# A change to a kernel

A Trainium2 kernel in raw Bass. Each change is traced through the code before it is run; then its result is given, and at the end why.

## The inputs

From the reference program:

~~~python
kernel_name = 'mk_conv_seq_d2_conv_nchw1024_r2_0e93b4'
~~~

The reference program's inputs, by name, type and shape:

~~~text
x: float32 [16, 512, 32, 32]
L0_conv_w1: float32 [32, 64, 144]
L0_conv_b1: float32 [2048]
L0_conv_w2: float32 [32, 16, 64]
L0_conv_b2: float32 [512]
L1_conv_theta_w: float32 [128, 512]
L1_conv_theta_b: float32 [128]
L1_conv_phi_w: float32 [128, 512]
L1_conv_phi_b: float32 [128]
L1_conv_g_w: float32 [128, 512]
L1_conv_g_b: float32 [128]
L1_conv_w_w: float32 [512, 128]
L1_conv_w_b: float32 [512]
L1_conv_bn_gamma: float32 [512]
L1_conv_bn_beta: float32 [512]
L1_conv_bn_mean: float32 [512]
L1_conv_bn_var: float32 [512]
~~~

## The kernel

This version passes the check below. Parts that the changes do not touch are left out, as marked.

~~~python
import concourse.bass as bass
from concourse import mybir
from contextlib import ExitStack
F32 = mybir.dt.float32
F32R = mybir.dt.float32r
ALU = mybir.AluOpType
ACT = mybir.ActivationFunctionType
AX = mybir.AxisListType
P = 128
BATCH, CHANNELS, SIDE = 16, 512, 32
PIXELS = SIDE * SIDE
PITCH = SIDE + 2
PADDED = PITCH * PITCH
BLOCKS = CHANNELS // P
HALF = PIXELS // 2
HALF_ROWS = SIDE // 2
HIDDEN, MODEL_CH, WINDOW = 64, 16, 144
MODELS = 32
GROUPS = BLOCKS
PAIRS = 4
SLOTS = 2 * GROUPS
GROUP_CHUNKS = 9
SHIFTS = [(0, 0)] + [(r, c) for r in (-1, 0, 1) for c in (-1, 0, 1) if (r, c) != (0, 0)]
QBLOCKS = PIXELS // P
QUARTER = 2 * P
QUARTERS = PIXELS // QUARTER
BN_EPS = 1e-5
def conv_attention(nc, x, w1_rows, w2_t, proj_t, ww, per_channel, out):
    with ExitStack() as ctx:
        def sb(name, shape, dt=F32):
            return ctx.enter_context(nc.sbuf_tensor(name, shape, dt))
        def sem(name):
            return ctx.enter_context(nc.semaphore(name))
        xp = sb("xp", [P, BLOCKS, PADDED])
        xp_hi = sb("xp_hi", [P, BLOCKS, PADDED], F32R)
        xp_lo = sb("xp_lo", [P, BLOCKS, PADDED], F32R)
# ... lines 37 to 42 left out
        w_mid_hi = sb("w_mid_hi", [P, GROUPS, PAIRS, P], F32R)
        w_mid_lo = sb("w_mid_lo", [P, GROUPS, PAIRS, P], F32R)
        w2s = sb("w2s", [P, GROUPS * PAIRS, 2 * MODEL_CH])
        wp_hi = sb("wp_hi", [P, 3, BLOCKS, P], F32R)
        wp_lo = sb("wp_lo", [P, 3, BLOCKS, P], F32R)
        ww_hi = sb("ww_hi", [P, CHANNELS], F32R)
        ww_lo = sb("ww_lo", [P, CHANNELS], F32R)
# ... lines 50 to 53 left out
        probs = sb("probs", [P, 2, PIXELS])
# ... lines 55 to 58 left out
        ident = sb("ident", [P, P])
# ... lines 60 to 64 left out
        bn_a = sb("bn_a", [P, BLOCKS])
        bn_b = sb("bn_b", [P, BLOCKS])
        neg_max = sb("neg_max", [P, 2])
        row_sum = sb("row_sum", [P, 2])
        row_inv = sb("row_inv", [P, 2])
        hidden_halves = hidden[:, :, :].rearrange("p q n -> p (q n)").rearrange("p (s n) -> p s n", s=2)
        stage = [probs[:, 0, :], probs[:, 1, :], hidden_halves[:, 0, :], hidden_halves[:, 0, :]]
        g_t = hidden_halves[:, 1, :]
        mid_raw = x1[:, 0:2, :].rearrange("p k n -> p (k n)").rearrange("p (g q m) -> p g q m", g=GROUPS, q=PAIRS)
        wp_raw = x1[:, 2:4, :].rearrange("p k n -> p (k n)")[:, 0:3 * BLOCKS * P].rearrange(
            "p (w k o) -> p w k o", w=3, k=BLOCKS)
        ww_raw = x1[:, 3, PIXELS - BLOCKS * P:PIXELS].rearrange("p (k o) -> p k o", k=BLOCKS)
        ps = ctx.enter_context(nc.psum_tensor("ps", [P, 8, HALF], F32))
        BANK_T, BANK_Y, BANK_Z = 4, 6, 7
        score_banks = [ps[:, 0:2, :], ps[:, 2:4, :]]
        def padded(t, k):
            return t[:, k, :].rearrange("p (h w) -> p h w", w=PITCH)
        def shifted(t, chunk, half):
            dr, dc = SHIFTS[chunk // BLOCKS]
            r0 = 1 + dr + HALF_ROWS * half
            return padded(t, chunk % BLOCKS)[:, r0:r0 + HALF_ROWS, 1 + dc:1 + dc + SIDE]
        def inside(t, k):
            return padded(t, k)[:, 1:1 + SIDE, 1:1 + SIDE]
        w_mid_loaded = sem("w_mid_loaded")
        w_l0_loaded = sem("w_l0_loaded")
        w_l1_loaded = sem("w_l1_loaded")
        borders_zero = sem("borders_zero")
        weights_zero = sem("weights_zero")
        ident_zero = sem("ident_zero")
        ident_ready = sem("ident_ready")
        w_mid_rounded = sem("w_mid_rounded")
        w_mid_split = sem("w_mid_split")
        wp_rounded = sem("wp_rounded")
# ... lines 98 to 102 left out
        ww_transposed = sem("ww_transposed")
        ww_rounded = sem("ww_rounded")
        ww_split = sem("ww_split")
        x_loaded = [sem("x_loaded_0"), sem("x_loaded_1"), sem("x_loaded_23")]
        xp_copied = sem("xp_copied")
        xp_rounded = sem("xp_rounded")
        xp_split = sem("xp_split")
        hidden_summed = sem("hidden_summed")
        hidden_ready = sem("hidden_ready")
        dx_summed = sem("dx_summed")
# ... lines 113 to 116 left out
        proj_biased = sem("proj_biased")
        tp_split = sem("tp_split")
        scored = sem("scored")
        max_found = sem("max_found")
        exp_done = sem("exp_done")
# ... lines 122 to 130 left out
        out_added = sem("out_added")
        stored = [sem("stored_0"), sem("stored_1")]
        TH, PH, G = 0, 1, 2
        T_PER = 2 * (QBLOCKS + 1)
        block = ctx.enter_context(nc.Block())
        @block.sync
        def _(sp):
            def load_x(n, k):
                sp.dma_start(stage[k], x[n, k * P:(k + 1) * P, :]).then_inc(x_loaded[min(k, 2)], 16)
            def load_first_blocks(n):
                sp.wait_ge(transposed, (n - 1) * T_PER)
                load_x(n, 0)
                load_x(n, 1)
# ... lines 144 to 147 left out
            def batch(n, has_next, has_second):
                if has_next:
                    sp.wait_ge(dx_summed, n * SLOTS + SLOTS)
                    load_x(n + 1, 2)
                    sp.wait_ge(xp_copied, (n + 1) * BLOCKS + 3)
                    load_x(n + 1, 3)
                for j in range(QUARTERS):
                    store_quarter(n, j)
                if has_second:
                    load_first_blocks(n + 2)
            load_x(0, 0)
            load_x(0, 1)
            load_x(0, 2)
            rows = w1_rows.rearrange("(g r) d -> r g d", g=GROUPS)
            sp.wait_ge(weights_zero, 1)
            for q in range(PAIRS):
                at, cut = 2 * P * q, 32 * q + 16
                sp.dma_start(mid_raw[0:cut, :, q, 0:HIDDEN], rows[at + P:at + P + cut]).then_inc(w_mid_loaded, 16)
                sp.dma_start(mid_raw[cut:P, :, q, HIDDEN:P], rows[at + P + cut:at + 2 * P]).then_inc(w_mid_loaded, 16)
            sp.wait_ge(xp_copied, 3)
            load_x(0, 3)
            for q in range(PAIRS):
                at = 2 * P * q
                sp.dma_start(w_first[32 * q:P, :, q, :], rows[at + 32 * q:at + P]).then_inc(w_l0_loaded, 16)
                sp.dma_start(w_last[0:32 * q + 32, :, q, :],
                             rows[at + 2 * P:at + 2 * P + 32 * q + 32]).then_inc(w_l0_loaded, 16)
# ... lines 174 to 189 left out
        W_MID_DMAS, W_L0_DMAS, W_L1_DMAS = 2 * PAIRS, 2 * PAIRS + 3, 4
        @block.tensor
        def _(pe):
            mm = nc.tensor.matmul
            def hidden_mid(n, s, q):
                half, grp = divmod(s, GROUPS)
                chunk = GROUP_CHUNKS * grp + 2 * q + 1
                if s > 0:
                    pe.wait_ge(hidden_ready, (n * SLOTS + s - 1) * PAIRS + q + 1)
                if s == 0 and q == 0:
                    pe.wait_ge(xp_split, n * BLOCKS + BLOCKS)
                mid_hi, mid_lo = w_mid_hi[:, grp, q, :], w_mid_lo[:, grp, q, :]
                for i, (w, image) in enumerate(((mid_hi, xp_hi), (mid_hi, xp_lo), (mid_lo, xp_hi))):
                    mm(ps[:, q, :], w, shifted(image, chunk, half), start=(i == 0), stop=False, skip_group_check=True)
            def hidden_ends(n, s, q):
                half, grp = divmod(s, GROUPS)
                chunk = GROUP_CHUNKS * grp + 2 * q
                mm(ps[0:HIDDEN, q, :], w_first[:, grp, q, :], shifted(xp, chunk, half), start=False, stop=True,
                   skip_group_check=True)
                mm(ps[HIDDEN:P, q, :], w_last[:, grp, q, :], shifted(xp, chunk + 2, half), start=False, stop=True,
                   skip_group_check=True).then_inc(hidden_summed, 1)
            def dx(n, s):
                pe.wait_ge(hidden_ready, n * SLOTS * PAIRS + (s + 1) * PAIRS)
                if s > 0:
                    pe.wait_ge(x1_ready, n * SLOTS + s)
                elif not (isinstance(n, int) and n == 0):
                    pe.wait_ge(out_added, n * 8)
                for q in range(PAIRS):
                    last = mm(ps[32 * q:32 * q + 32, BANK_Z, :], w2s[:, (s % GROUPS) * PAIRS + q, :],
                              hidden[:, q, :], start=True, stop=True)
                last.then_inc(dx_summed, 1)
            def project(n, half, w):
                bank = ps[:, BANK_T + (half * 3 + w) % 2, :]
                if w == TH:
                    pe.wait_ge(x1_split, n * SLOTS + GROUPS * (half + 1))
                step = half * 3 + w
                if step == 2 or step == 3:
                    pe.wait_ge(tp_split, n * 4 + step - 1)
                elif step == 4:
                    pe.wait_ge(proj_biased, n * 6 + 3)
                elif step == 5:
                    pe.wait_ge(tp_split, n * 4 + 3)
                cols = slice(half * HALF, (half + 1) * HALF)
                for k in range(BLOCKS):
                    mm(bank, wp_hi[:, w, k, :], x1_hi[:, k, cols], start=(k == 0), stop=False)
                    mm(bank, wp_hi[:, w, k, :], x1_lo[:, k, cols], start=False, stop=False)
                    last = mm(bank, wp_lo[:, w, k, :], x1_hi[:, k, cols], start=False, stop=(k == BLOCKS - 1))
                last.then_inc(projected, 1)
            def scores(n, i):
                if i == 0:
                    pe.wait_ge(tp_split, n * 4 + 4)
                if i >= 2:
                    pe.wait_ge(exp_done, n * QBLOCKS + i - 1)
                rows = slice(i * P, (i + 1) * P)
                for half in range(2):
                    bank, cols = ps[:, 2 * (i % 2) + half, :], slice(half * HALF, (half + 1) * HALF)
                    mm(bank, tp_hi[:, TH, rows], tp_hi[:, PH, cols], start=True, stop=False)
                    mm(bank, tp_hi[:, TH, rows], tp_lo[:, PH, cols], start=False, stop=False)
                    last = mm(bank, tp_lo[:, TH, rows], tp_hi[:, PH, cols], start=False, stop=True)
                last.then_inc(scored, 1)
            def transpose(n, tau):
                for u in range(2):
                    if tau == 0:
                        pe.wait_ge(proj_biased, n * 6 + 6)
                        src = g_t
                        if u == 0:
                            pe.wait_ge(tp_split, n * 4 + 4)
                    else:
                        if u == 0:
                            pe.wait_ge(normalized, n * QBLOCKS + tau)
                        pe.wait_ge(t_split, n * T_PER + 2 * (tau - 1) + u + 1)
                        src = probs[:, (tau - 1) % 2, :]
                    for v in range(4):
                        c = (4 * u + v) * P
                        last = nc.tensor.transpose(ps[:, BANK_T + u, v * P:(v + 1) * P], src[:, c:c + P], ident[:, :])
                    last.then_inc(transposed, 1)
# ... lines 266 to 276 left out
            def output(n, j, v):
                if v == 0:
                    pe.wait_ge(y_split, n * QUARTERS + j + 1)
                if j > 0 or v > 0:
                    pe.wait_ge(out_added, n * 8 + 2 * j + v)
                for e in range(2):
                    c = slice((2 * v + e) * P, (2 * v + e + 1) * P)
                    bank = ps[:, BANK_Z, e * QUARTER:(e + 1) * QUARTER]
                    mm(bank, ww_hi[:, c], y_hi[:, :], start=True, stop=False)
                    mm(bank, ww_hi[:, c], y_lo[:, :], start=False, stop=False)
                    last = mm(bank, ww_lo[:, c], y_hi[:, :], start=False, stop=True)
                last.then_inc(z_summed, 1)
            def image_slots(n, first_slot):
                for s in range(first_slot, SLOTS):
                    for q in range(PAIRS):
                        hidden_mid(n, s, q)
                    hidden_ends(n, s, 0)
                    dx(n, s - 1)
                    for q in range(1, PAIRS):
                        hidden_ends(n, s, q)
            def batch(n, has_next):
                project(n, 0, TH)
                dx(n, SLOTS - 1)
                project(n, 0, PH)
                project(n, 0, G)
                project(n, 1, TH)
                project(n, 1, PH)
                scores(n, 0)
                project(n, 1, G)
                scores(n, 1)
# ... lines 307 to 336 left out
                output(n, QUARTERS - 1, 0)
                output(n, QUARTERS - 1, 1)
                if has_next:
                    image_slots(n + 1, 1)
            pe.wait_ge(ident_ready, 1)
            pe.wait_ge(w_mid_split, 1)
            pe.wait_ge(w_l0_loaded, 16 * W_L0_DMAS)
            for q in range(PAIRS):
                hidden_mid(0, 0, q)
            for q in range(PAIRS):
                hidden_ends(0, 0, q)
            pe.wait_ge(ww_scaled, BLOCKS)
            for k in range(BLOCKS):
                last = nc.tensor.transpose(ps[:, BANK_T, k * P:(k + 1) * P], ww_raw[:, k, :], ident[:, :])
            last.then_inc(ww_transposed, 1)
            image_slots(0, 1)
            pe.wait_ge(wp_split, 1)
            pe.wait_ge(ww_split, 1)
            with pe.Fori(0, BATCH - 1) as n:
                batch(n, True)
            batch(BATCH - 1, False)
        @block.scalar
        def _(act):
            activation = nc.scalar.activation
            def relu(n, s, q):
                act.wait_ge(hidden_summed, n * SLOTS * PAIRS + s * PAIRS + q + 1)
                if q == 0 and s > 0:
                    act.wait_ge(dx_summed, n * SLOTS + s)
                grp = s % GROUPS
                activation(hidden[:, q, :], ps[:, q, :], ACT.Relu,
                           bias=b1s[:, grp * PAIRS + q:grp * PAIRS + q + 1]).then_inc(hidden_ready, 1)
            def round_x1(n, s):
                half, grp = divmod(s, GROUPS)
                act.wait_ge(x1_ready, n * SLOTS + s + 1)
                cols = slice(half * HALF, (half + 1) * HALF)
                nc.scalar.copy(x1_hi[:, grp, cols], x1[:, grp, cols]).then_inc(x1_rounded, 1)
            def bias_projection(n, half, w):
                step = half * 3 + w
                act.wait_ge(projected, n * 6 + step + 1)
                cols = slice(half * HALF, (half + 1) * HALF)
                if step == G:
                    act.wait_ge(dx_summed, n * SLOTS + SLOTS)
                dst = g_t[:, cols] if w == G else tp_hi[:, w, cols]
                activation(dst, ps[:, BANK_T + step % 2, :], ACT.Identity,
                           bias=pbs[:, w:w + 1]).then_inc(proj_biased, 1)
            def exp_rows(n, i):
                act.wait_ge(max_found, n * QBLOCKS + i + 1)
                if i < 2:
                    act.wait_ge(xp_copied, last_x_copied(n, i))
                else:
                    act.wait_ge(transposed, n * T_PER + 2 * i)
                activation(probs[:, i % 2, :], score_banks[i % 2], ACT.Exp, bias=neg_max[:, i % 2:i % 2 + 1],
                           accum_out=row_sum[:, i % 2:i % 2 + 1]).then_inc(exp_done, 1)
            def last_x_copied(n, i):
                return (n + 1) * BLOCKS + i + 1 if not (isinstance(n, int) and n == BATCH - 1) else BATCH * BLOCKS
            def round_transposed(n, tau):
                for u in range(2):
                    act.wait_ge(transposed, n * T_PER + 2 * tau + u + 1)
                    src = ps[:, BANK_T + u, :].rearrange("p (m n) -> p m n", m=4)
                    if tau == 0:
                        dst = g_hi[:, 4 * u:4 * u + 4, :]
                    else:
                        if u == 0 and tau >= 3 and tau % 2 == 1:
                            act.wait_ge(y_summed, n * QUARTERS + (tau - 1) // 2)
                        c = (tau - 1) % 2 * P
                        dst = pt_hi[:, 4 * u:4 * u + 4, c:c + P]
                    nc.scalar.copy(dst, src).then_inc(t_rounded, 1)
            def round_y(n, j):
                act.wait_ge(y_summed, n * QUARTERS + j + 1)
                if j > 0:
                    act.wait_ge(z_summed, n * 8 + 2 * j)
                nc.scalar.copy(y_hi[:, :], ps[:, BANK_Y, 0:QUARTER]).then_inc(y_rounded, 1)
            def round_image(n, k):
                act.wait_ge(xp_copied, n * BLOCKS + k + 1)
                nc.scalar.copy(xp_hi[:, k, :], xp[:, k, :]).then_inc(xp_rounded, 1)
            def image_slots(n, first_slot):
                for s in range(first_slot, SLOTS):
                    relu(n, s, 0)
                    round_x1(n, s - 1)
                    for q in range(1, PAIRS):
                        relu(n, s, q)
            def batch(n, has_next):
                bias_projection(n, 0, TH)
                round_x1(n, SLOTS - 1)
                if has_next:
                    round_image(n + 1, 0)
                bias_projection(n, 0, PH)
                if has_next:
                    round_image(n + 1, 1)
                bias_projection(n, 0, G)
                bias_projection(n, 1, TH)
                bias_projection(n, 1, PH)
                if has_next:
                    round_image(n + 1, 2)
                bias_projection(n, 1, G)
                exp_rows(n, 0)
                exp_rows(n, 1)
                round_transposed(n, 0)
                for i in range(QBLOCKS):
                    j = i // 2
                    if i % 2 == 0 and j > 0:
                        round_y(n, j - 1)
                    round_transposed(n, i + 1)
                    if i + 2 < QBLOCKS:
                        exp_rows(n, i + 2)
                    if has_next and i == 0:
                        round_image(n + 1, 3)
                if has_next:
                    relu(n + 1, 0, 0)
                    relu(n + 1, 0, 1)
                round_y(n, QUARTERS - 1)
                if has_next:
                    relu(n + 1, 0, 2)
                    relu(n + 1, 0, 3)
                    image_slots(n + 1, 1)
            act.wait_ge(w_mid_loaded, 16 * W_MID_DMAS)
            nc.scalar.copy(w_mid_hi[:, :, :, :], mid_raw).then_inc(w_mid_rounded, 1)
            for k in range(BLOCKS):
                round_image(0, k)
            act.wait_ge(w_l1_loaded, 16 * W_L1_DMAS)
            nc.scalar.copy(wp_hi[:, :, :, :], wp_raw).then_inc(wp_rounded, 1)
            act.wait_ge(w_l0_loaded, 16 * W_L0_DMAS)
            for q in range(PAIRS):
                relu(0, 0, q)
            act.wait_ge(var_ready, 1)
            nc.scalar.sqrt(bn_b[:, :], bn_a[:, :]).then_inc(std_ready, 1)
            act.wait_ge(ww_transposed, 1)
            nc.scalar.copy(ww_hi[:, :], ps[:, BANK_T, :]).then_inc(ww_rounded, 1)
            image_slots(0, 1)
            nc.scalar.preload_act_table(ACT.Exp)
            with act.Fori(0, BATCH - 1) as n:
                batch(n, True)
            batch(BATCH - 1, False)
        @block.vector
        def _(dve):
            stt = nc.vector.scalar_tensor_tensor
            def sum_x1(n, s):
                half, grp = divmod(s, GROUPS)
                dve.wait_ge(dx_summed, n * SLOTS + s + 1)
                image = inside(xp, grp)[:, half * HALF_ROWS:(half + 1) * HALF_ROWS, :]
                stt(out=x1[:, grp, half * HALF:(half + 1) * HALF].rearrange("p (h w) -> p h w", w=SIDE),
                    in0=ps[:, BANK_Z, :].rearrange("p (h w) -> p h w", w=SIDE), scalar=b2s[:, grp:grp + 1],
                    in1=image, op0=ALU.add, op1=ALU.add).then_inc(x1_ready, 1)
            def split_x1(n, s):
                half, grp = divmod(s, GROUPS)
                cols = slice(half * HALF, (half + 1) * HALF)
                dve.wait_ge(x1_rounded, n * SLOTS + s + 1)
                nc.vector.tensor_tensor(x1_lo[:, grp, cols], x1[:, grp, cols], x1_hi[:, grp, cols].bitcast(F32),
                                        ALU.subtract).then_inc(x1_split, 1)
            def split_projection(n, half, w):
                step = half * 3 + w
                dve.wait_ge(proj_biased, n * 6 + step + 1)
                cols = slice(half * HALF, (half + 1) * HALF)
                stt(out=tp_lo[:, w, cols], in0=ps[:, BANK_T + step % 2, :], scalar=pbs[:, w:w + 1],
                    in1=tp_hi[:, w, cols].bitcast(F32), op0=ALU.add, op1=ALU.subtract).then_inc(tp_split, 1)
            def copy_image(n, k):
                dve.wait_ge(x_loaded[min(k, 2)], (n + 1) * 16 if k < 2 else (n * 2 + k - 1) * 16)
                nc.vector.tensor_copy(inside(xp, k), stage[k].rearrange("p (h w) -> p h w", w=SIDE)
                                      ).then_inc(xp_copied, 1)
            def find_max(n, i):
                dve.wait_ge(scored, n * QBLOCKS + i + 1)
                nc.vector.tensor_reduce(neg_max[:, i % 2:i % 2 + 1], score_banks[i % 2], op=ALU.max, axis=AX.XY,
                                        negate=True).then_inc(max_found, 1)
            def invert_sum(n, i):
                e = slice(i % 2, i % 2 + 1)
                dve.wait_ge(exp_done, n * QBLOCKS + i + 1)
                nc.vector.reciprocal(row_inv[:, e], row_sum[:, e]).then_inc(inv_done, 1)
            def split_transposed(n, tau):
                for u in range(2):
                    dve.wait_ge(t_rounded, n * T_PER + 2 * tau + u + 1)
                    src = ps[:, BANK_T + u, :].rearrange("p (m n) -> p m n", m=4)
                    if tau == 0:
                        hi, lo = (t[:, 4 * u:4 * u + 4, :] for t in (g_hi, g_lo))
                    else:
                        c = (tau - 1) % 2 * P
                        hi, lo = (t[:, 4 * u:4 * u + 4, c:c + P] for t in (pt_hi, pt_lo))
                    nc.vector.tensor_tensor(lo, src, hi.bitcast(F32), ALU.subtract).then_inc(t_split, 1)
# ... lines 514 to 517 left out
            def add_out(n, j, v):
                dve.wait_ge(z_summed, n * 8 + 2 * j + v + 1)
                for e in range(2):
                    k = 2 * v + e
                    place = x1[:, k, j * QUARTER:(j + 1) * QUARTER]
                    last = stt(out=place, in0=ps[:, BANK_Z, e * QUARTER:(e + 1) * QUARTER],
                               scalar=shift[:, k:k + 1], in1=place, op0=ALU.add, op1=ALU.add)
                last.then_inc(out_added, 1)
            def batch(n, has_next):
# ... lines 527 to 532 left out
                split_projection(n, 0, PH)
                if has_next:
                    copy_image(n + 1, 1)
                split_projection(n, 1, TH)
                split_projection(n, 1, PH)
                if has_next:
                    copy_image(n + 1, 2)
                find_max(n, 0)
                find_max(n, 1)
                invert_sum(n, 0)
                split_transposed(n, 0)
                for i in range(QBLOCKS):
                    j = i // 2
# ... lines 546 to 553 left out
                    split_transposed(n, i + 1)
                    if i % 2 == 1 and j > 0:
                        add_out(n, j - 1, 1)
                    if has_next and i == 0:
                        copy_image(n + 1, 3)
                split_y(n, QUARTERS - 1)
                add_out(n, QUARTERS - 1, 0)
                add_out(n, QUARTERS - 1, 1)
# ... lines 562 to 567 left out
                    for s in range(GROUPS, SLOTS - 1):
                        sum_x1(n + 1, s)
                        split_x1(n + 1, s)
            nc.vector.memset(mid_raw, 0.0)
            nc.vector.memset(w_first[:, :, :, :], 0.0)
            nc.vector.memset(w_last[:, :, :, :], 0.0)
            nc.vector.memset(w2s[:, :, :], 0.0).then_inc(weights_zero, 1)
            dve.wait_ge(borders_zero, 1)
            copy_image(0, 0)
            copy_image(0, 1)
            dve.wait_ge(w_mid_rounded, 1)
            nc.vector.tensor_tensor(w_mid_lo[:, :, :, :], mid_raw, w_mid_hi[:, :, :, :].bitcast(F32),
                                    ALU.subtract).then_inc(w_mid_split, 1)
            copy_image(0, 2)
            copy_image(0, 3)
            dve.wait_ge(wp_rounded, 1)
            nc.vector.tensor_tensor(wp_lo[:, :, :, :], wp_raw, wp_hi[:, :, :, :].bitcast(F32),
                                    ALU.subtract).then_inc(wp_split, 1)
            steps = [0]
            def chain(instruction):
                steps[0] += 1
                instruction.then_inc(bn_step, 1)
                dve.wait_ge(bn_step, steps[0])
            WB, GAMMA, BETA, MEAN, VAR = range(5)
# ... lines 592 to 604 left out
            chain(tt(shift[:, :], shift[:, :], bn[:, BETA, :], ALU.add))
            for k in range(BLOCKS):
                ts(ww_raw[:, k, :], ww_raw[:, k, :], inv[:, k:k + 1], None, ALU.mult).then_inc(ww_scaled, 1)
            dve.wait_ge(ww_rounded, 1)
            tt(ww_lo[:, :], ps[:, BANK_T, :], ww_hi[:, :].bitcast(F32), ALU.subtract).then_inc(ww_split, 1)
            for s in range(SLOTS - 1):
                sum_x1(0, s)
                split_x1(0, s)
            with dve.Fori(0, BATCH - 1) as n:
# ... lines 614 to 616 left out
        def _(pool):
            def normalize(n, i):
                pool.wait_ge(inv_done, n * QBLOCKS + i + 1)
                rows = probs[:, i % 2, :]
                nc.gpsimd.tensor_tensor(rows, rows, row_inv[:, i % 2:i % 2 + 1].to_broadcast([P, PIXELS]),
                                        ALU.mult).then_inc(normalized, 1)
            def split_image(n, k):
                pool.wait_ge(xp_rounded, n * BLOCKS + k + 1)
                nc.gpsimd.tensor_tensor(xp_lo[:, k, :], xp[:, k, :], xp_hi[:, k, :].bitcast(F32),
                                        ALU.subtract).then_inc(xp_split, 1)
            def batch(n, has_next):
                if has_next:
                    for k in range(3):
                        split_image(n + 1, k)
                for i in range(QBLOCKS):
                    normalize(n, i)
                    if has_next and i == 1:
                        split_image(n + 1, 3)
            nc.gpsimd.memset(xp[:, :, :], 0.0).then_inc(borders_zero, 1)
            nc.gpsimd.memset(ident[:, :], 0.0).then_inc(ident_zero, 1)
            pool.wait_ge(ident_zero, 1)
            nc.gpsimd.affine_select(out=ident[:, :], in_=ident[:, :], compare_op=ALU.not_equal, fill=1.0, base=0,
                                    pattern=[[-1, P]], channel_multiplier=1).then_inc(ident_ready, 1)
            for k in range(BLOCKS):
                split_image(0, k)
            with pool.Fori(0, BATCH - 1) as n:
                batch(n, True)
            batch(BATCH - 1, False)
def kernel(x, L0_conv_w1, L0_conv_b1, L0_conv_w2, L0_conv_b2, L1_conv_theta_w, L1_conv_theta_b, L1_conv_phi_w,
# ... lines 646 to 663 left out
    aps = {name: nc.dram_tensor(f"in_{name}", a.shape, mybir.dt.from_np(a.dtype), kind="ExternalInput").ap()
           for name, a in arrays.items()}
    out = nc.dram_tensor("out", (BATCH, CHANNELS, PIXELS), F32, kind="ExternalOutput").ap()
# ... lines 667 to 670 left out
~~~

## The check

Each version is built for the chip and then run in the instruction-level simulator with its race detector on. The run must end, and the outputs must be finite and agree with the reference within bounds. A version can fail by a data race, a semaphore race, a deadlock, NaN or inf, wrong values, a read of memory that it has not written, or a refusal by the build. The simulator fills memory that was never written with NaN and refuses most reads of bytes that still belong to an earlier tile.

## Change 1, to the kernel above

~~~diff
--- before.py
+++ after.py
@@ -24,6 +24,9 @@
 QBLOCKS = PIXELS // P
 QUARTER = 2 * P
 QUARTERS = PIXELS // QUARTER
+ROWS_HELD = 4
+ARRIVAL = (1, 3, 0, 2)
+BY_VECTOR = 2
 BN_EPS = 1e-5
 def conv_attention(nc, x, w1_rows, w2_t, proj_t, ww, per_channel, out):
     with ExitStack() as ctx:
@@ -65,11 +68,14 @@
         bn_a = sb("bn_a", [P, BLOCKS])
         bn_b = sb("bn_b", [P, BLOCKS])
         neg_max = sb("neg_max", [P, 2])
-        row_sum = sb("row_sum", [P, 2])
-        row_inv = sb("row_inv", [P, 2])
+        row_sum = sb("row_sum", [P, ROWS_HELD])
+        row_inv = sb("row_inv", [P, ROWS_HELD])
         hidden_halves = hidden[:, :, :].rearrange("p q n -> p (q n)").rearrange("p (s n) -> p s n", s=2)
-        stage = [probs[:, 0, :], probs[:, 1, :], hidden_halves[:, 0, :], hidden_halves[:, 0, :]]
+        softmax_rows = [probs[:, 0, :], probs[:, 1, :], hidden_halves[:, 0, :], hidden_halves[:, 1, :]]
         g_t = hidden_halves[:, 1, :]
+        def stage(n, a):
+            whole = isinstance(n, int) and n == 0
+            return softmax_rows[a if whole else min(a, 2)]
         mid_raw = x1[:, 0:2, :].rearrange("p k n -> p (k n)").rearrange("p (g q m) -> p g q m", g=GROUPS, q=PAIRS)
         wp_raw = x1[:, 2:4, :].rearrange("p k n -> p (k n)")[:, 0:3 * BLOCKS * P].rearrange(
             "p (w k o) -> p w k o", w=3, k=BLOCKS)
@@ -89,6 +95,7 @@
         w_l0_loaded = sem("w_l0_loaded")
         w_l1_loaded = sem("w_l1_loaded")
         borders_zero = sem("borders_zero")
+        w_mid_zero = sem("w_mid_zero")
         weights_zero = sem("weights_zero")
         ident_zero = sem("ident_zero")
         ident_ready = sem("ident_ready")
@@ -103,10 +110,11 @@
         ww_transposed = sem("ww_transposed")
         ww_rounded = sem("ww_rounded")
         ww_split = sem("ww_split")
-        x_loaded = [sem("x_loaded_0"), sem("x_loaded_1"), sem("x_loaded_23")]
+        x_loaded = [sem(f"x_loaded_{a}") for a in range(BLOCKS)]
         xp_copied = sem("xp_copied")
         xp_rounded = sem("xp_rounded")
-        xp_split = sem("xp_split")
+        xp_split_odd = sem("xp_split_odd")
+        xp_split_even = sem("xp_split_even")
         hidden_summed = sem("hidden_summed")
         hidden_ready = sem("hidden_ready")
         dx_summed = sem("dx_summed")
@@ -131,12 +139,15 @@
         out_added = sem("out_added")
         stored = [sem("stored_0"), sem("stored_1")]
         TH, PH, G = 0, 1, 2
+        PROJECTIONS = [(0, TH), (0, PH), (0, G), (1, PH), (1, TH), (1, G)]
+        TP_ORDER = [p for p in PROJECTIONS if p[1] != G]
         T_PER = 2 * (QBLOCKS + 1)
         block = ctx.enter_context(nc.Block())
         @block.sync
         def _(sp):
-            def load_x(n, k):
-                sp.dma_start(stage[k], x[n, k * P:(k + 1) * P, :]).then_inc(x_loaded[min(k, 2)], 16)
+            def load_x(n, a):
+                k = ARRIVAL[a]
+                sp.dma_start(stage(n, a), x[n, k * P:(k + 1) * P, :]).then_inc(x_loaded[a], 16)
             def load_first_blocks(n):
                 sp.wait_ge(transposed, (n - 1) * T_PER)
                 load_x(n, 0)
@@ -157,15 +168,15 @@
                     load_first_blocks(n + 2)
             load_x(0, 0)
             load_x(0, 1)
-            load_x(0, 2)
             rows = w1_rows.rearrange("(g r) d -> r g d", g=GROUPS)
-            sp.wait_ge(weights_zero, 1)
+            sp.wait_ge(w_mid_zero, 1)
             for q in range(PAIRS):
                 at, cut = 2 * P * q, 32 * q + 16
                 sp.dma_start(mid_raw[0:cut, :, q, 0:HIDDEN], rows[at + P:at + P + cut]).then_inc(w_mid_loaded, 16)
                 sp.dma_start(mid_raw[cut:P, :, q, HIDDEN:P], rows[at + P + cut:at + 2 * P]).then_inc(w_mid_loaded, 16)
-            sp.wait_ge(xp_copied, 3)
+            load_x(0, 2)
             load_x(0, 3)
+            sp.wait_ge(weights_zero, 1)
             for q in range(PAIRS):
                 at = 2 * P * q
                 sp.dma_start(w_first[32 * q:P, :, q, :], rows[at + 32 * q:at + P]).then_inc(w_l0_loaded, 16)
@@ -196,14 +207,16 @@
                 chunk = GROUP_CHUNKS * grp + 2 * q + 1
                 if s > 0:
                     pe.wait_ge(hidden_ready, (n * SLOTS + s - 1) * PAIRS + q + 1)
-                if s == 0 and q == 0:
-                    pe.wait_ge(xp_split, n * BLOCKS + BLOCKS)
+                elif q < 2:
+                    pe.wait_ge(xp_split_odd, n * BY_VECTOR + q + 1)
                 mid_hi, mid_lo = w_mid_hi[:, grp, q, :], w_mid_lo[:, grp, q, :]
                 for i, (w, image) in enumerate(((mid_hi, xp_hi), (mid_hi, xp_lo), (mid_lo, xp_hi))):
                     mm(ps[:, q, :], w, shifted(image, chunk, half), start=(i == 0), stop=False, skip_group_check=True)
             def hidden_ends(n, s, q):
                 half, grp = divmod(s, GROUPS)
                 chunk = GROUP_CHUNKS * grp + 2 * q
+                if s == 0 and q == 0:
+                    pe.wait_ge(xp_split_even, (n + 1) * (BLOCKS - BY_VECTOR))
                 mm(ps[0:HIDDEN, q, :], w_first[:, grp, q, :], shifted(xp, chunk, half), start=False, stop=True,
                    skip_group_check=True)
                 mm(ps[HIDDEN:P, q, :], w_last[:, grp, q, :], shifted(xp, chunk + 2, half), start=False, stop=True,
@@ -219,16 +232,15 @@
                               hidden[:, q, :], start=True, stop=True)
                 last.then_inc(dx_summed, 1)
             def project(n, half, w):
-                bank = ps[:, BANK_T + (half * 3 + w) % 2, :]
-                if w == TH:
+                step = PROJECTIONS.index((half, w))
+                bank = ps[:, BANK_T + step % 2, :]
+                if step in (0, 3):
                     pe.wait_ge(x1_split, n * SLOTS + GROUPS * (half + 1))
-                step = half * 3 + w
-                if step == 2 or step == 3:
-                    pe.wait_ge(tp_split, n * 4 + step - 1)
-                elif step == 4:
-                    pe.wait_ge(proj_biased, n * 6 + 3)
-                elif step == 5:
-                    pe.wait_ge(tp_split, n * 4 + 3)
+                if step >= 2:
+                    if PROJECTIONS[step - 2][1] == G:
+                        pe.wait_ge(proj_biased, n * 6 + step - 1)
+                    else:
+                        pe.wait_ge(tp_split, n * 4 + TP_ORDER.index(PROJECTIONS[step - 2]) + 1)
                 cols = slice(half * HALF, (half + 1) * HALF)
                 for k in range(BLOCKS):
                     mm(bank, wp_hi[:, w, k, :], x1_hi[:, k, cols], start=(k == 0), stop=False)
@@ -237,7 +249,7 @@
                 last.then_inc(projected, 1)
             def scores(n, i):
                 if i == 0:
-                    pe.wait_ge(tp_split, n * 4 + 4)
+                    pe.wait_ge(tp_split, n * 4 + 3)
                 if i >= 2:
                     pe.wait_ge(exp_done, n * QBLOCKS + i - 1)
                 rows = slice(i * P, (i + 1) * P)
@@ -250,15 +262,16 @@
             def transpose(n, tau):
                 for u in range(2):
                     if tau == 0:
-                        pe.wait_ge(proj_biased, n * 6 + 6)
                         src = g_t
                         if u == 0:
                             pe.wait_ge(tp_split, n * 4 + 4)
+                        else:
+                            pe.wait_ge(proj_biased, n * 6 + 6)
                     else:
                         if u == 0:
                             pe.wait_ge(normalized, n * QBLOCKS + tau)
                         pe.wait_ge(t_split, n * T_PER + 2 * (tau - 1) + u + 1)
-                        src = probs[:, (tau - 1) % 2, :]
+                        src = softmax_rows[(tau - 1) % ROWS_HELD]
                     for v in range(4):
                         c = (4 * u + v) * P
                         last = nc.tensor.transpose(ps[:, BANK_T + u, v * P:(v + 1) * P], src[:, c:c + P], ident[:, :])
@@ -286,21 +299,20 @@
                     mm(bank, ww_hi[:, c], y_lo[:, :], start=False, stop=False)
                     last = mm(bank, ww_lo[:, c], y_hi[:, :], start=False, stop=True)
                 last.then_inc(z_summed, 1)
-            def image_slots(n, first_slot):
-                for s in range(first_slot, SLOTS):
-                    for q in range(PAIRS):
-                        hidden_mid(n, s, q)
-                    hidden_ends(n, s, 0)
-                    dx(n, s - 1)
-                    for q in range(1, PAIRS):
-                        hidden_ends(n, s, q)
+            def image_slot(n, s):
+                for q in range(PAIRS):
+                    hidden_mid(n, s, q)
+                hidden_ends(n, s, 0)
+                dx(n, s - 1)
+                for q in range(1, PAIRS):
+                    hidden_ends(n, s, q)
             def batch(n, has_next):
                 project(n, 0, TH)
                 dx(n, SLOTS - 1)
                 project(n, 0, PH)
                 project(n, 0, G)
+                project(n, 1, PH)
                 project(n, 1, TH)
-                project(n, 1, PH)
                 scores(n, 0)
                 project(n, 1, G)
                 scores(n, 1)
@@ -337,19 +349,24 @@
                 output(n, QUARTERS - 1, 0)
                 output(n, QUARTERS - 1, 1)
                 if has_next:
-                    image_slots(n + 1, 1)
-            pe.wait_ge(ident_ready, 1)
-            pe.wait_ge(w_mid_split, 1)
+                    for s in range(1, SLOTS):
+                        image_slot(n + 1, s)
             pe.wait_ge(w_l0_loaded, 16 * W_L0_DMAS)
             for q in range(PAIRS):
+                pe.wait_ge(w_mid_split, 1)
                 hidden_mid(0, 0, q)
             for q in range(PAIRS):
                 hidden_ends(0, 0, q)
+            for s in range(1, GROUPS):
+                pe.wait_ge(w_mid_split, s + 1)
+                image_slot(0, s)
+            pe.wait_ge(ident_ready, 1)
             pe.wait_ge(ww_scaled, BLOCKS)
             for k in range(BLOCKS):
-                last = nc.tensor.transpose(ps[:, BANK_T, k * P:(k + 1) * P], ww_raw[:, k, :], ident[:, :])
+                last = nc.tensor.transpose(ps[:, BANK_Y, k * P:(k + 1) * P], ww_raw[:, k, :], ident[:, :])
             last.then_inc(ww_transposed, 1)
-            image_slots(0, 1)
+            for s in range(GROUPS, SLOTS):
+                image_slot(0, s)
             pe.wait_ge(wp_split, 1)
             pe.wait_ge(ww_split, 1)
             with pe.Fori(0, BATCH - 1) as n:
@@ -371,7 +388,7 @@
                 cols = slice(half * HALF, (half + 1) * HALF)
                 nc.scalar.copy(x1_hi[:, grp, cols], x1[:, grp, cols]).then_inc(x1_rounded, 1)
             def bias_projection(n, half, w):
-                step = half * 3 + w
+                step = PROJECTIONS.index((half, w))
                 act.wait_ge(projected, n * 6 + step + 1)
                 cols = slice(half * HALF, (half + 1) * HALF)
                 if step == G:
@@ -381,14 +398,17 @@
                            bias=pbs[:, w:w + 1]).then_inc(proj_biased, 1)
             def exp_rows(n, i):
                 act.wait_ge(max_found, n * QBLOCKS + i + 1)
-                if i < 2:
+                if i < 3:
                     act.wait_ge(xp_copied, last_x_copied(n, i))
                 else:
-                    act.wait_ge(transposed, n * T_PER + 2 * i)
-                activation(probs[:, i % 2, :], score_banks[i % 2], ACT.Exp, bias=neg_max[:, i % 2:i % 2 + 1],
-                           accum_out=row_sum[:, i % 2:i % 2 + 1]).then_inc(exp_done, 1)
+                    act.wait_ge(transposed, n * T_PER + 2 * (i - ROWS_HELD) + 4)
+                e = slice(i % ROWS_HELD, i % ROWS_HELD + 1)
+                activation(softmax_rows[i % ROWS_HELD], score_banks[i % 2], ACT.Exp,
+                           bias=neg_max[:, i % 2:i % 2 + 1], accum_out=row_sum[:, e]).then_inc(exp_done, 1)
             def last_x_copied(n, i):
-                return (n + 1) * BLOCKS + i + 1 if not (isinstance(n, int) and n == BATCH - 1) else BATCH * BLOCKS
+                if isinstance(n, int) and n == BATCH - 1:
+                    return BATCH * BLOCKS
+                return (n + 1) * BLOCKS + (i + 1 if i < 2 else BLOCKS)
             def round_transposed(n, tau):
                 for u in range(2):
                     act.wait_ge(transposed, n * T_PER + 2 * tau + u + 1)
@@ -406,41 +426,45 @@
                 if j > 0:
                     act.wait_ge(z_summed, n * 8 + 2 * j)
                 nc.scalar.copy(y_hi[:, :], ps[:, BANK_Y, 0:QUARTER]).then_inc(y_rounded, 1)
-            def round_image(n, k):
-                act.wait_ge(xp_copied, n * BLOCKS + k + 1)
-                nc.scalar.copy(xp_hi[:, k, :], xp[:, k, :]).then_inc(xp_rounded, 1)
-            def image_slots(n, first_slot):
-                for s in range(first_slot, SLOTS):
-                    relu(n, s, 0)
-                    round_x1(n, s - 1)
-                    for q in range(1, PAIRS):
-                        relu(n, s, q)
+            def round_image(n, a):
+                act.wait_ge(xp_copied, n * BLOCKS + a + 1)
+                nc.scalar.copy(xp_hi[:, ARRIVAL[a], :], xp[:, ARRIVAL[a], :]).then_inc(xp_rounded, 1)
+            def image_slot(n, s):
+                relu(n, s, 0)
+                round_x1(n, s - 1)
+                for q in range(1, PAIRS):
+                    relu(n, s, q)
             def batch(n, has_next):
                 bias_projection(n, 0, TH)
                 round_x1(n, SLOTS - 1)
+                bias_projection(n, 0, PH)
                 if has_next:
                     round_image(n + 1, 0)
-                bias_projection(n, 0, PH)
+                bias_projection(n, 0, G)
                 if has_next:
                     round_image(n + 1, 1)
-                bias_projection(n, 0, G)
+                bias_projection(n, 1, PH)
+                if has_next:
+                    round_image(n + 1, 2)
                 bias_projection(n, 1, TH)
-                bias_projection(n, 1, PH)
-                if has_next:
-                    round_image(n + 1, 2)
+                if has_next:
+                    round_image(n + 1, 3)
+                exp_rows(n, 0)
                 bias_projection(n, 1, G)
-                exp_rows(n, 0)
                 exp_rows(n, 1)
                 round_transposed(n, 0)
                 for i in range(QBLOCKS):
                     j = i // 2
-                    if i % 2 == 0 and j > 0:
-                        round_y(n, j - 1)
-                    round_transposed(n, i + 1)
-                    if i + 2 < QBLOCKS:
-                        exp_rows(n, i + 2)
-                    if has_next and i == 0:
-                        round_image(n + 1, 3)
+                    if i % 2 == 0:
+                        if i + 2 < QBLOCKS:
+                            exp_rows(n, i + 2)
+                        if j > 0:
+                            round_y(n, j - 1)
+                        round_transposed(n, i + 1)
+                    else:
+                        round_transposed(n, i + 1)
+                        if i + 2 < QBLOCKS:
+                            exp_rows(n, i + 2)
                 if has_next:
                     relu(n + 1, 0, 0)
                     relu(n + 1, 0, 1)
@@ -448,22 +472,28 @@
                 if has_next:
                     relu(n + 1, 0, 2)
                     relu(n + 1, 0, 3)
-                    image_slots(n + 1, 1)
+                    for s in range(1, SLOTS):
+                        image_slot(n + 1, s)
+            round_image(0, 0)
             act.wait_ge(w_mid_loaded, 16 * W_MID_DMAS)
-            nc.scalar.copy(w_mid_hi[:, :, :, :], mid_raw).then_inc(w_mid_rounded, 1)
-            for k in range(BLOCKS):
-                round_image(0, k)
-            act.wait_ge(w_l1_loaded, 16 * W_L1_DMAS)
-            nc.scalar.copy(wp_hi[:, :, :, :], wp_raw).then_inc(wp_rounded, 1)
+            for grp in range(GROUPS):
+                nc.scalar.copy(w_mid_hi[:, grp, :, :], mid_raw[:, grp, :, :]).then_inc(w_mid_rounded, 1)
+                if grp < BLOCKS - 1:
+                    round_image(0, grp + 1)
             act.wait_ge(w_l0_loaded, 16 * W_L0_DMAS)
             for q in range(PAIRS):
                 relu(0, 0, q)
+            act.wait_ge(w_l1_loaded, 16 * W_L1_DMAS)
+            nc.scalar.copy(wp_hi[:, :, :, :], wp_raw).then_inc(wp_rounded, 1)
             act.wait_ge(var_ready, 1)
             nc.scalar.sqrt(bn_b[:, :], bn_a[:, :]).then_inc(std_ready, 1)
+            nc.scalar.preload_act_table(ACT.Exp)
+            for s in range(1, GROUPS):
+                image_slot(0, s)
             act.wait_ge(ww_transposed, 1)
-            nc.scalar.copy(ww_hi[:, :], ps[:, BANK_T, :]).then_inc(ww_rounded, 1)
-            image_slots(0, 1)
-            nc.scalar.preload_act_table(ACT.Exp)
+            nc.scalar.copy(ww_hi[:, :], ps[:, BANK_Y, :]).then_inc(ww_rounded, 1)
+            for s in range(GROUPS, SLOTS):
+                image_slot(0, s)
             with act.Fori(0, BATCH - 1) as n:
                 batch(n, True)
             batch(BATCH - 1, False)
@@ -484,21 +514,26 @@
                 nc.vector.tensor_tensor(x1_lo[:, grp, cols], x1[:, grp, cols], x1_hi[:, grp, cols].bitcast(F32),
                                         ALU.subtract).then_inc(x1_split, 1)
             def split_projection(n, half, w):
-                step = half * 3 + w
+                step = PROJECTIONS.index((half, w))
                 dve.wait_ge(proj_biased, n * 6 + step + 1)
                 cols = slice(half * HALF, (half + 1) * HALF)
                 stt(out=tp_lo[:, w, cols], in0=ps[:, BANK_T + step % 2, :], scalar=pbs[:, w:w + 1],
                     in1=tp_hi[:, w, cols].bitcast(F32), op0=ALU.add, op1=ALU.subtract).then_inc(tp_split, 1)
-            def copy_image(n, k):
-                dve.wait_ge(x_loaded[min(k, 2)], (n + 1) * 16 if k < 2 else (n * 2 + k - 1) * 16)
-                nc.vector.tensor_copy(inside(xp, k), stage[k].rearrange("p (h w) -> p h w", w=SIDE)
+            def copy_image(n, a):
+                dve.wait_ge(x_loaded[a], (n + 1) * 16)
+                nc.vector.tensor_copy(inside(xp, ARRIVAL[a]), stage(n, a).rearrange("p (h w) -> p h w", w=SIDE)
                                       ).then_inc(xp_copied, 1)
+            def split_image(n, a):
+                k = ARRIVAL[a]
+                dve.wait_ge(xp_rounded, n * BLOCKS + a + 1)
+                nc.vector.tensor_tensor(xp_lo[:, k, :], xp[:, k, :], xp_hi[:, k, :].bitcast(F32),
+                                        ALU.subtract).then_inc(xp_split_odd, 1)
             def find_max(n, i):
                 dve.wait_ge(scored, n * QBLOCKS + i + 1)
                 nc.vector.tensor_reduce(neg_max[:, i % 2:i % 2 + 1], score_banks[i % 2], op=ALU.max, axis=AX.XY,
                                         negate=True).then_inc(max_found, 1)
             def invert_sum(n, i):
-                e = slice(i % 2, i % 2 + 1)
+                e = slice(i % ROWS_HELD, i % ROWS_HELD + 1)
                 dve.wait_ge(exp_done, n * QBLOCKS + i + 1)
                 nc.vector.reciprocal(row_inv[:, e], row_sum[:, e]).then_inc(inv_done, 1)
             def split_transposed(n, tau):
@@ -533,13 +568,16 @@
                 split_projection(n, 0, PH)
                 if has_next:
                     copy_image(n + 1, 1)
+                    split_image(n + 1, 0)
+                    copy_image(n + 1, 2)
+                split_projection(n, 1, PH)
+                if has_next:
+                    split_image(n + 1, 1)
+                    copy_image(n + 1, 3)
                 split_projection(n, 1, TH)
-                split_projection(n, 1, PH)
-                if has_next:
-                    copy_image(n + 1, 2)
                 find_max(n, 0)
+                invert_sum(n, 0)
                 find_max(n, 1)
-                invert_sum(n, 0)
                 split_transposed(n, 0)
                 for i in range(QBLOCKS):
                     j = i // 2
@@ -554,8 +592,6 @@
                     split_transposed(n, i + 1)
                     if i % 2 == 1 and j > 0:
                         add_out(n, j - 1, 1)
-                    if has_next and i == 0:
-                        copy_image(n + 1, 3)
                 split_y(n, QUARTERS - 1)
                 add_out(n, QUARTERS - 1, 0)
                 add_out(n, QUARTERS - 1, 1)
@@ -568,18 +604,24 @@
                     for s in range(GROUPS, SLOTS - 1):
                         sum_x1(n + 1, s)
                         split_x1(n + 1, s)
-            nc.vector.memset(mid_raw, 0.0)
+            nc.vector.memset(mid_raw, 0.0).then_inc(w_mid_zero, 1)
             nc.vector.memset(w_first[:, :, :, :], 0.0)
             nc.vector.memset(w_last[:, :, :, :], 0.0)
             nc.vector.memset(w2s[:, :, :], 0.0).then_inc(weights_zero, 1)
             dve.wait_ge(borders_zero, 1)
             copy_image(0, 0)
             copy_image(0, 1)
-            dve.wait_ge(w_mid_rounded, 1)
-            nc.vector.tensor_tensor(w_mid_lo[:, :, :, :], mid_raw, w_mid_hi[:, :, :, :].bitcast(F32),
-                                    ALU.subtract).then_inc(w_mid_split, 1)
+            split_image(0, 0)
+            def split_w_mid(grp):
+                dve.wait_ge(w_mid_rounded, grp + 1)
+                nc.vector.tensor_tensor(w_mid_lo[:, grp, :, :], mid_raw[:, grp, :, :],
+                                        w_mid_hi[:, grp, :, :].bitcast(F32), ALU.subtract).then_inc(w_mid_split, 1)
+            split_w_mid(0)
+            split_image(0, 1)
             copy_image(0, 2)
             copy_image(0, 3)
+            for grp in range(1, GROUPS):
+                split_w_mid(grp)
             dve.wait_ge(wp_rounded, 1)
             nc.vector.tensor_tensor(wp_lo[:, :, :, :], wp_raw, wp_hi[:, :, :, :].bitcast(F32),
                                     ALU.subtract).then_inc(wp_split, 1)
@@ -605,9 +647,12 @@
             chain(tt(shift[:, :], shift[:, :], bn[:, BETA, :], ALU.add))
             for k in range(BLOCKS):
                 ts(ww_raw[:, k, :], ww_raw[:, k, :], inv[:, k:k + 1], None, ALU.mult).then_inc(ww_scaled, 1)
+            for s in range(GROUPS - 1):
+                sum_x1(0, s)
+                split_x1(0, s)
             dve.wait_ge(ww_rounded, 1)
-            tt(ww_lo[:, :], ps[:, BANK_T, :], ww_hi[:, :].bitcast(F32), ALU.subtract).then_inc(ww_split, 1)
-            for s in range(SLOTS - 1):
+            tt(ww_lo[:, :], ps[:, BANK_Y, :], ww_hi[:, :].bitcast(F32), ALU.subtract).then_inc(ww_split, 1)
+            for s in range(GROUPS - 1, SLOTS - 1):
                 sum_x1(0, s)
                 split_x1(0, s)
             with dve.Fori(0, BATCH - 1) as n:
@@ -617,28 +662,30 @@
         def _(pool):
             def normalize(n, i):
                 pool.wait_ge(inv_done, n * QBLOCKS + i + 1)
-                rows = probs[:, i % 2, :]
-                nc.gpsimd.tensor_tensor(rows, rows, row_inv[:, i % 2:i % 2 + 1].to_broadcast([P, PIXELS]),
+                rows, e = softmax_rows[i % ROWS_HELD], slice(i % ROWS_HELD, i % ROWS_HELD + 1)
+                nc.gpsimd.tensor_tensor(rows, rows, row_inv[:, e].to_broadcast([P, PIXELS]),
                                         ALU.mult).then_inc(normalized, 1)
-            def split_image(n, k):
-                pool.wait_ge(xp_rounded, n * BLOCKS + k + 1)
+            def split_image(n, a):
+                k = ARRIVAL[a]
+                pool.wait_ge(xp_rounded, n * BLOCKS + a + 1)
                 nc.gpsimd.tensor_tensor(xp_lo[:, k, :], xp[:, k, :], xp_hi[:, k, :].bitcast(F32),
-                                        ALU.subtract).then_inc(xp_split, 1)
+                                        ALU.subtract).then_inc(xp_split_even, 1)
             def batch(n, has_next):
                 if has_next:
-                    for k in range(3):
-                        split_image(n + 1, k)
-                for i in range(QBLOCKS):
+                    split_image(n + 1, 2)
+                normalize(n, 0)
+                normalize(n, 1)
+                if has_next:
+                    split_image(n + 1, 3)
+                for i in range(2, QBLOCKS):
                     normalize(n, i)
-                    if has_next and i == 1:
-                        split_image(n + 1, 3)
             nc.gpsimd.memset(xp[:, :, :], 0.0).then_inc(borders_zero, 1)
             nc.gpsimd.memset(ident[:, :], 0.0).then_inc(ident_zero, 1)
             pool.wait_ge(ident_zero, 1)
             nc.gpsimd.affine_select(out=ident[:, :], in_=ident[:, :], compare_op=ALU.not_equal, fill=1.0, base=0,
                                     pattern=[[-1, P]], channel_multiplier=1).then_inc(ident_ready, 1)
-            for k in range(BLOCKS):
-                split_image(0, k)
+            split_image(0, 2)
+            split_image(0, 3)
             with pool.Fori(0, BATCH - 1) as n:
                 batch(n, True)
             batch(BATCH - 1, False)
~~~

### Trace

1. Hunks in order.
- Constants ROWS_HELD=4, ARRIVAL=(1,3,0,2), BY_VECTOR=2.
- `row_sum` and `row_inv` become [P,4]. `softmax_rows` is probs 0, probs 1, hidden half 0, hidden half 1. `stage(n, a)` uses all four for image 0, and otherwise `min(a, 2)`.
- Semaphores: `w_mid_zero`, four `x_loaded`, `xp_split_odd` and `xp_split_even`.
- `PROJECTIONS` and `TP_ORDER` reorder the projections.
- SP prologue: loads 2 and 3 move, and `sp.wait_ge(xp_copied, 3)` goes.
- PE: waits in `hidden_mid`, `hidden_ends`, `project`, `scores` and `transpose`. The ww transposes move to BANK_Y after slot 3.
- ACT: new exp targets and waits, new order of rounding, exp and `round_y`; the prologue is split by group.
- DVE: two image splits, new copy order, prologue split by group.
- Pool: the other two splits, with normalize on four rows.

2. Do the blocks arrive where PE reads them? For slot 0, `chunk = 2 * q + 1` gives 1, 3, 5, 7, so the blocks are 1, 3, 1, 3. ARRIVAL puts block 1 at a=0 and block 3 at a=1. DVE increments `xp_split_odd` for those two, and PE waits for n*2+1 at q=0 and n*2+2 at q=1. The ends use chunks 0, 2, 4, 6, 8, which are blocks 0 and 2. Their wait is `xp_split_even` at (n+1)*2, incremented by Pool for a=2 and a=3. That count implies rounding, hence copying. Slots above 0 come later on PE.

3. Projection order. The steps are (0,TH), (0,PH), (0,G), (1,PH), (1,TH), (1,G). ACT issues its biases in that order, and DVE splits in TP_ORDER.
- Step 2 waits for tp_split 1, step 3 for tp_split 2 and x1_split 8, step 4 for proj_biased 3, step 5 for tp_split 3. Each frees the bank used two steps before.
- `scores(n, 0)` at tp_split 3 has both PH halves and TH half 0. Rows 4 and up need TH half 1. Their exp wait leads back to max_found 1, and `find_max(n, 0)` follows `split_projection(n, 1, TH)` on DVE with proj_biased waited.
- Transpose 0, u=0, overwrites bank 4, last used by step 4, which DVE reads for tp_split 4. It reads g_t half 0. For u=1, bank 5 and g_t half 1 are covered by proj_biased 6.
These counts agree.

4. Softmax rows in `hidden`. Could exp row 2 overwrite a staged image block or dx input? It waits for xp_copied (n+2)*4, so both uses of half 0 are over; load 2 itself waited for dx_summed n*8+8. In the last batch the copy wait is trivially met, but ACT already waited for dx_summed in bias (0,G). Row 3 overwrites g_t and waits for transposed n*18+2, both tau=0 transposes. Row 4 waits for +4, so tau=1, reader of row 0, is done; row 7 waits for +10, tau=4, reader of row 3.

5. Can `relu(n + 1, 0, 0)` overwrite row 6, or relu q=2 overwrite row 7? ACT reaches them after `round_transposed(n, 8)`, which waits for transposed n*18+18. All readers have finished.

6. `row_sum` and `row_inv`. Exp i reuses slot i-4 after the transpose of that row, which waited for `normalized`, which waited for `inv_done`. `neg_max` still has two columns; `find_max` i waits for `scored`, and `scores(n, i)` waits for exp_done i-1, so the reader is done.

7. The batch front for a cycle. DVE: copy 1, split_image 0 (needs ACT round 0, after bias (0,PH)), copy 2, split (1,PH), split_image 1 (ACT round 1, after bias (0,G)), copy 3, split (1,TH). ACT: round 2 after bias (1,PH), bias (1,TH), round 3, exp 0. Copy 3 needs SP's load, which needs xp_copied +3, already given by copy 2. Exp 0 needs scores 0, issued before `project(n, 1, G)`. `invert_sum(n, 0)` needs exp 0 only. No cycle appears.

8. The loop. ACT at even i now issues exp i+2 before `round_y(n, j - 1)`. At i=2, exp 4 needs max_found 5 before y_rounded 1 is given. If DVE called split_y, or PE called output, ahead of find_max 4 or scores 4, this would hang. Those calls lie in the left-out parts of both batches, so no cycle can be shown.

9. Prologue. ACT: round 0, w_mid group 0, round 1, group 1, round 2, group 2, round 3, group 3. DVE: copies 0 and 1, split_image 0, split_w_mid 0, split_image 1, copies 2 and 3, groups 1 to 3. Each wait has its producer ahead. `sum_x1(0, 0)` overwrites mid_raw after `split_w_mid(3)` and all four ACT copies. Block 2 and the first half of block 3 hold wp_raw, overwritten after wp_split on the same engine with wp_rounded waited. ww_raw sits in columns 512 up of block 3, written by slot 7 only.

10. The moved ww transposes. PE runs slots 1 to 3, then writes bank 6; ACT copies it after its slots 1 to 3; DVE waits for ww_rounded after sums 0 to 2. dx(0,2) needs x1_ready 2, and dx(0,3) in slot 4 needs x1_ready 3, both already produced. PE waits for ww_split before its batches, so bank 6 is free. The write is a full [P,512] fp32 bank.

11. The removed wait. `sp.wait_ge(xp_copied, 3)` kept load 3 off stage 2. `stage(0, 3)` is now hidden half 1, so that use is gone. Relu (0,0,q) writes hidden only after xp_split_even 2, hence after copies 2 and 3. But image 1's first two blocks must also be loaded in the prologue, into probs 0 and 1, which copies 0 and 1 of image 0 read. `load_first_blocks(1)` would wait only for transposed 0. The removed line ordered this if nothing else does; the deciding lines (174 to 189) are left out. A missing wait there would be a data race, with x_loaded[0] also incremented early.

12. Later images are ordered: load (n+2,0) waits for transposed (n+1)*18, behind exp (n,0), which waited for copy (n+1,0). Copies into xp follow dx(n,7) as before as far as printed. x_loaded waits of (n+1)*16 match one load per image. Space grows by 16 bytes per partition.

13. Weighing. The printed lines give no certain fault. The riskiest new access is exp into hidden half 1, closed by transposed n*T_PER+2, and relu over rows 6 and 7, closed by `round_transposed(n, 8)`. Two risks rest on unseen lines: the first loads of image 1 after the removed wait, the likelier fault, and the order around `round_y`. The forecast is a pass, with a data race as the main alternative.

Verdict before the run: it passes the check (chance of passing: 64 in 100).

### Result

The version passed the check.

## Why change 1 passed

A near version failed with a semaphore race:

~~~text
SemaphoreRace: DVE (I-2240) waits for semaphore $121 x_loaded_23 >= 16, which can be met by SP (I-63) (incremented it to 16) and also by SP (I-64) (incremented it to 32): on hardware the wait may pass after either.
~~~

From that version to this one:

~~~diff
--- before.py
+++ after.py
@@ -111,5 +111,5 @@
         ww_rounded = sem("ww_rounded")
         ww_split = sem("ww_split")
-        x_loaded = [sem("x_loaded_0"), sem("x_loaded_1"), sem("x_loaded_23")]
+        x_loaded = [sem(f"x_loaded_{a}") for a in range(BLOCKS)]
         xp_copied = sem("xp_copied")
         xp_rounded = sem("xp_rounded")
@@ -148,5 +148,5 @@
             def load_x(n, a):
                 k = ARRIVAL[a]
-                sp.dma_start(stage(n, a), x[n, k * P:(k + 1) * P, :]).then_inc(x_loaded[min(a, 2)], 16)
+                sp.dma_start(stage(n, a), x[n, k * P:(k + 1) * P, :]).then_inc(x_loaded[a], 16)
             def load_first_blocks(n):
                 sp.wait_ge(transposed, (n - 1) * T_PER)
@@ -521,5 +521,5 @@
                     in1=tp_hi[:, w, cols].bitcast(F32), op0=ALU.add, op1=ALU.subtract).then_inc(tp_split, 1)
             def copy_image(n, a):
-                dve.wait_ge(x_loaded[min(a, 2)], (n + 1) * 16 if a < 2 else (n * 2 + a - 1) * 16)
+                dve.wait_ge(x_loaded[a], (n + 1) * 16)
                 nc.vector.tensor_copy(inside(xp, ARRIVAL[a]), stage(n, a).rearrange("p (h w) -> p h w", w=SIDE)
                                       ).then_inc(xp_copied, 1)
~~~

The weakest place is the pair `load_x(0, 2)` and `load_x(0, 3)`, which SP now issues one after the other. The change removes `sp.wait_ge(xp_copied, 3)`, so load 3 no longer waits for load 2 to be copied out of its stage.

The near version kept one semaphore for both loads, `x_loaded[min(a, 2)]`. Its `copy_image(0, 2)` waited for (0 * 2 + 2 - 1) * 16 = 16. The message says that this wait on `x_loaded_23` can be met by SP I-63 and also by I-64. Only loads with a of 2 or 3 increment that semaphore, so the increments to 16 and 32 are the loads of a=2 and a=3 of image 0.

The Trainium skill's page "DMA: Bandwidth & Descriptors" gives the hardware side. A DMA's engines finish independently, and with two DMAs in flight on one semaphore, increments of the later one can fill the count before the earlier one has landed. Arrival 2, which is block 0 by `ARRIVAL`, could then be copied before its data has landed.

The passing version gives each arrival its own semaphore: `sem(f"x_loaded_{a}")`, `.then_inc(x_loaded[a], 16)` and `dve.wait_ge(x_loaded[a], (n + 1) * 16)`. Only load a of image n can then complete that count. The kernel before the change was safe with the shared semaphore because load 3 of image 0 waited for xp_copied 3, and later images waited for `(n + 1) * BLOCKS + 3`.

The deciding rule comes from the message and that page. The simulator pass does not show how the chip behaves.

The trace in hindsight. The forecast was right, but its reasons close the main risk only in part. Step 12 has the deciding fact, "match one load per image", without saying why it matters. Step 11 follows the removed wait for buffer reuse and misses that it also kept two loads from being in flight at once on one semaphore; step 13 then names other accesses as riskiest.

Step 9 contains a false statement: ww_raw is "written by slot 7 only". Among the `sum_x1` slots this holds, but `ts(ww_raw[:, k, :], ...)` writes it too, and `add_out` later writes those x1 columns.

Steps 8 and 11 rested on left-out lines. The pass settles both for the simulator: no hang around `round_y`, and no race on the first loads of image 1.

To carry over. When a change removes a wait between two DMAs that increment one semaphore, check whether a lower-count wait can now be met by the later DMA, and if so give each load in flight its own semaphore.
